# A change to a kernel

A Trainium2 kernel in raw Bass. Each change is traced through the code before it is run; then its result is given, and at the end why.

## The inputs

From the reference program:

~~~python
kernel_name = 'mk_decoder_postln_d1_seqx_r8_4365b9'
~~~

The reference program's inputs, by name, type and shape:

~~~text
x: float32 [8, 128, 128]
ctx_1024: float32 [8, 77, 128]
L0_attn_w_qkv: float32 [128, 3072]
L0_attn_w_conv: float32 [16, 1, 13, 1]
L0_attn_w_fc: float32 [1024, 128]
L0_attn_b_fc: float32 [128]
L0_ffn_gate_w: float32 [128, 8]
L0_ffn_w1: float32 [8, 128, 512]
L0_ffn_b1: float32 [8, 512]
L0_ffn_w2: float32 [8, 512, 128]
L0_ffn_b2: float32 [8, 128]
~~~

## The kernel

This version passes the check below. Parts that the changes do not touch are left out, as marked.

~~~python
from contextlib import ExitStack
import concourse.bass as bass
from concourse import mybir
F32 = mybir.dt.float32
U32 = mybir.dt.uint32
ALU = mybir.AluOpType
ACT = mybir.ActivationFunctionType
AX_X = mybir.AxisListType.X
P = 128
B, N, D = 8, 128, 128
H, DH = 16, 64
M = 32
L = N // M
ITERS = 6
K = 13
S = 77
E, F = 8, 512
FK = F // P
PAIRS = H // 2
HG = H // 4
GROUPS = B * HG
CH = 4
GC = GROUPS // CH
NB = B * N // P + E - 1
EPS = 1e-5
BANK = 512
QKL_BANKS = (6, 7, 0, 1, 4, 5, 6, 7)
WT_BANKS = (4, 5, 0, 1, 6, 7)
GG_VECTOR = (5, 7, 9, 11, 13, 15)
U_VECTOR = (0, 2)
U_SCALAR = (1, 3, 4, 5, 6, 7)
GG_SCALAR = tuple(h for h in range(H) if h not in GG_VECTOR)
ROW = D + 2
NS = 3
LOADS = ((0, 2), (2, 6), (6, NB))
HB = B // 2
DE = D + E
EARLY = 4
XA_BANK = (6, 4)
def cubic_factors():
    r = 4.0
    for _ in range(60):
        r -= (((r - 7) * r + 15) * r - 13) / ((3 * r - 14) * r + 15)
    return r, r - 7, 13 / r
ROOT, QB, QA = cubic_factors()
def program(nc, x, ctx_in, w_qkv, w_conv, w_fc, b_fc, gate_w, w1, b1, w2, b2, out):
    ctx = ExitStack()
    with ctx:
        def sb(name, shape, dtype=F32):
            return ctx.enter_context(nc.sbuf_tensor(name, shape, dtype))
        def sem(name):
            return ctx.enter_context(nc.semaphore(name))
        banks = ctx.enter_context(nc.psum_tensor("banks", [P, 8, BANK], F32))
        bank = [banks[:, i, :] for i in range(8)]
# ... lines 55 to 60 left out
        WT = sb("WT", [P, 3, PAIRS, D])
        wfc = sb("wfc", [P, PAIRS, D])
        NV = sb("NV", [P, H, D])
        qkl = sb("qkl", [P, PAIRS, 2, B * M])
        GG = sb("GG", [P, B, 2, H, M])
# ... lines 66 to 68 left out
        YT = sb("YT", [P, 2, BANK])
        A2 = sb("A2", [P, GROUPS, M])
        A2T = sb("A2T", [P, GROUPS, M])
        V = sb("V", [P, GROUPS, 2, M])
        MM = sb("MM", [P, GROUPS, 2, M])
        GB = sb("GB", [P, GROUPS, M])
# ... lines 75 to 86 left out
        before = sb("before", [P, P])
# ... lines 88 to 100 left out
        CC = gg_flat[:, 0:4096].rearrange("p (b h m) -> p b h m", b=B, h=H)
        U = gg_flat[:, 4096:8192].rearrange("p (b g d) -> p b g d", b=B, g=HG)
        CT = A1[:].rearrange("p b h m -> p (b h m)").rearrange("p (b g n) -> p b g n", b=B, g=HG)
        xTr = GB[:].rearrange("p g m -> p (g m)").rearrange("p (b n) -> p b n", b=B)
        R = E3
# ... lines 106 to 112 left out
        gwc = res[:, D:DE]
        x2e = MM[:].rearrange("p g w m -> p (g w m)")[:, 0:B * ROW].rearrange("p (b c) -> p b c", b=B)
        x2 = x2e[:, :, 0:D]
        b2s = A1[:].rearrange("p b h m -> p (b h m)")[:, 0:E * D].rearrange("p (e d) -> p e d", e=E)
# ... lines 117 to 126 left out
        Q = WT[:].rearrange("p w a d -> p (w a d)")[:, 0:GROUPS * M].rearrange("p (g m) -> p g m", g=GROUPS)
# ... lines 128 to 153 left out
        CT_mm, CT_even, CT_odd = sem("CT_mm"), sem("CT_even"), sem("CT_odd")
        PV_mm, MQ_ready, QM_mm, V_ready = sem("PV_mm"), sem("MQ_ready"), sem("QM_mm"), sem("V_ready")
        U_mm, U_vector, U_scalar = sem("U_mm"), sem("U_vector"), sem("U_scalar")
        attn_mm, var_ready, std_ready, x1_ready = sem("attn_mm"), sem("var_ready"), sem("std_ready"), sem("x1_ready")
# ... lines 158 to 176 left out
        padded = nc.dram_tensor("padded_taps", (H, 2 * P - 1), F32)
        xs_dram = nc.dram_tensor("sorted_tokens", (NB * P, ROW), F32)
        toeplitz = bass.AP(padded, 0, [[1, P], [2 * P - 1, H], [1, N]])
        cols = {}
        at = 0
# ... lines 182 to 193 left out
        def stat(name, lo=0, n=None):
            a, k = cols[name]
            return st[:, a + lo:a + lo + (k if n is None else n)]
        steps = ITERS * CH
        def expert_numbers(engine, lo, hi):
            _, values = nc.values_load_multi_w_load_instructions(expert_u[0:1, lo:hi], engines=[engine], min_val=0,
                                                                 max_val=E - 1)
            return list(values)
        def xa(n):
            return banks[:, XA_BANK[n]:XA_BANK[n] + 2, 0:2 * DE].rearrange("p k (b c) -> p k b c", b=2)
        def xa_of(b):
            return xa(b // HB)[:, b % HB // 2, b % 2, :]
        def slot_rows(t):
            return t.ap().rearrange("(j p) c -> p j c", p=P)
        def GG_stored(h):
            if h in GG_VECTOR:
                return GG_vector, GG_VECTOR.index(h) + 1
            return GG_scalar, GG_SCALAR.index(h) + 1
        def quad(q):
            return slice(M * q, M * (q + 1))
        block = ctx.enter_context(nc.Block())
        @block.sync
# ... lines 216 to 242 left out
        def _(pool):
# ... lines 244 to 275 left out
            for q in range(4):
                eye = ident[quad(q), quad(q)]
                nc.gpsimd.tensor_scalar(eye_a[quad(q), :], eye, QA, None, ALU.mult).then_inc(const_ready, 1)
            pool.wait_ge(const_ready, 1 + E + 4)
            nc.gpsimd.tensor_copy(res[:, 0:D], ident[:]).then_inc(res_ready, 1)
# ... lines 281 to 290 left out
            for b in range(B):
# ... lines 292 to 295 left out
                nc.gpsimd.tensor_tensor(A1[:, b], A1[:, b], stat("rs1", H * b, H).unsqueeze(2)
                                        .broadcast_to([P, H, M]), ALU.mult).then_inc(A1_ready, 1)
            pool.wait_ge(QM_mm, steps)
            nc.gpsimd.memset(xs, 0.0).then_inc(xs_zero, 1)
            pool.wait_ge(counting_ready, 1)
# ... lines 301 to 312 left out
            def deviation(n):
                lo = HB * (n % 2)
                pool.wait_ge(var_ready, n + 1)
                nc.gpsimd.tensor_tensor(stat("rstd", lo, HB), stat("sd", lo, HB), stat("mhalf").broadcast_to([P, HB]),
                                        ALU.pow).then_inc(std_ready, 1)
            def sort_rows(n, lo, hi):
                pool.wait_ge(x2_ready, hi)
                pool.wait_ge(weight_ready, n + 1)
                pool.wait_ge(slot_ready, n + 1)
                for b in range(lo, hi):
                    nc.gpsimd.indirect_dma_start(out=xs_dram.ap(),
                                                 out_offset=bass.IndirectOffsetOnAxis(slot_u[:, b:b + 1], 0),
                                                 in_=x2e[:, b, :], in_offset=None).then_inc(xs_sent, 16)
# ... lines 326 to 328 left out
            pool.wait_ge(number_ready, B)
            sort_rows(0, 0, HB // 2)
            deviation(3)
            sort_rows(0, HB // 2, HB)
            sort_rows(1, HB, B)
            def slot_deviation(j):
                pool.wait_ge(slot_var, j + 1)
                nc.gpsimd.tensor_tensor(stat("rstd", j, 1), stat("sd", j, 1), stat("mhalf"), ALU.pow
                                        ).then_inc(slot_rstd, 1)
            slot_deviation(0)
            for j in range(NB):
                if j + 1 < NB:
                    slot_deviation(j + 1)
                pool.wait_ge(number_ready, B + 1 + sum(j >= lo for lo, _ in LOADS[1:]))
                pool.wait_ge(ys_ready, j + 1)
                nc.gpsimd.indirect_dma_start(out=out.rearrange("b n d -> (b n) d"),
                                             out_offset=bass.IndirectOffsetOnAxis(number_u[:, j:j + 1], 0),
                                             in_=ys[:, j, :], in_offset=None, bounds_check=B * N - 1,
                                             oob_is_err=False).then_inc(rows_sent, 16)
        @block.tensor
        def _(pe):
            mm, tr = nc.tensor.matmul, nc.tensor.transpose
            pe.wait_ge(ident_ready, 1)
            pe.wait_ge(in_x, 16)
            for b in range(B):
                i = tr(bank[b // 4][:, P * (b % 4):P * (b % 4 + 1)], x_sb[:, b, :], ident[:])
                if b % 4 == 3:
                    i.then_inc(xT_mm, 1)
            def weights_transposed(pairs):
                for m in pairs:
                    n = m // 4
                    i = tr(bank[WT_BANKS[n]][:, P * (m % 4):P * (m % 4) + P], wqkv[:, P * m:P * m + P], ident[:])
                if m % 4 == 3:
                    i.then_inc(WT_mm, 1)
            pe.wait_ge(in_wq, 16)
            weights_transposed(range(0, 4))
            weights_transposed(range(4, 8))
            pe.wait_ge(xl_ready, 2)
            pe.wait_ge(in_wk, 16)
            def landmarks(p):
                if p == 2:
                    pe.wait_ge(xT_ready, 2)
                if p == 4:
                    pe.wait_ge(WT_ready, 2)
                if p >= 6:
                    pe.wait_ge(qkl_even if p % 2 == 0 else qkl_odd, 1)
                for w in range(2):
                    i = mm(bank[QKL_BANKS[p]][:, 256 * w:256 * w + 256], wqkv[:, 1024 * w + P * p:1024 * w + P * p + P],
                           xl, start=True, stop=True)
                i.then_inc(qkl_mm, 1)
            def sim2(hg):
                pe.wait_ge(qkl_even, hg + 1)
                pe.wait_ge(qkl_odd, hg + 1)
                for b in range(B):
                    for h in range(4 * hg, 4 * hg + 4):
                        k = slice(DH * (h % 2), DH * (h % 2) + DH)
                        c = ((b % 4) * HG + hg) * M
                        i = mm(bank[2 + b // 4][quad(h % 4), c:c + M], qkl[k, h // 2, 0, M * b:M * b + M],
                               qkl[k, h // 2, 1, M * b:M * b + M], start=True, stop=True)
                    if hg == HG - 1 and b % 4 == 3:
                        i.then_inc(sim2_mm, 1)
            for p in range(PAIRS):
                landmarks(p)
                if p in (3, 5, 7):
                    sim2((p - 3) // 2)
            pe.wait_ge(qkl_even, 2)
            pe.wait_ge(qkl_odd, 2)
            weights_transposed(range(8, 12))
            weights_transposed(range(12, 16))
            sim2(HG - 1)
            pe.wait_ge(in_wv, 16)
            weights_transposed(range(16, 20))
            weights_transposed(range(20, 24))
            pe.wait_ge(WT_ready, 4)
            for h in range(H):
                if h in (2, 3):
                    pe.wait_ge(WT_ready, h + 3)
                if h in (6, 7):
                    pe.wait_ge(sim2_shift, h - 5)
                if h >= 8:
                    pe.wait_ge(*GG_stored(h - 8))
                k = slice(DH * (h % 2), DH * (h % 2) + DH)
                mm(bank[(4 + h) % 8][:, 0:256], WT[k, 0, h // 2, :], qkl[k, h // 2, 1, :], start=True, stop=True)
                mm(bank[(4 + h) % 8][:, 256:512], WT[k, 1, h // 2, :], qkl[k, h // 2, 0, :],
                   start=True, stop=True).then_inc(GG_mm, 1)
            def peaks():
                pe.wait_ge(peak_ready, 1)
                for w in range(2):
                    i = tr(bank[3][0:1, P * w:P * w + P], stat("peak", w, 1), ident[:])
                i.then_inc(peak_mm, 1)
            def scale():
                pe.wait_ge(const_ready, 1)
                pe.wait_ge(cinv_ready, 1)
                mm(bank[3][:, 256:257], ones[:], stat("cinv")[0:1, :], start=True, stop=True).then_inc(c_mm, 1)
            def head_values(n, first, second):
                for p in range(4 * n, 4 * n + 4):
                    for w in range(2):
                        k = slice(DH * w, DH * w + DH)
                        c = P * (p % 4)
                        i = mm(bank[second if w else first][:, c:c + P], WT[k, 2, p, :], wfc[k, p, :],
                               start=True, stop=True)
                i.then_inc(NV_mm, 1)
            def first_contexts():
                for b in range(4):
                    i = tr(bank[0][:, S * b:S * b + S], ctxn[:, b, :], ident[0:S, 0:S])
                i.then_inc(ctxT_mm, 1)
            def small_transposes():
                for b in range(4, B):
                    tr(bank[7][:, S * (b % 4):S * (b % 4) + S], ctxn[:, b, :], ident[0:S, 0:S])
                tr(bank[7][:, 4 * S:4 * S + E * FK], b1n, ident[0:E * FK, 0:E * FK])
                pe.wait_ge(route_const, 3 + 8 + NB + E)
                pe.wait_ge(in_gate, 16)
                mm(bank[7][:, BANK - P - E:BANK - P], ones_pp[:], gw[:], start=True, stop=True)
                mm(bank[7][:, BANK - P:BANK], ones_pp[:], before[:], start=True, stop=True).then_inc(ctxT_mm, 1)
            def squares(n):
                for g in range(16 * n, 16 * n + 16):
                    for q in range(4):
                        t = A2T[quad(q), g, :]
                        i = mm(bank[3 + n][quad(q), M * (g % 16):M * (g % 16) + M], t, t, start=True, stop=True)
                i.then_inc(P0_mm, 1)
            pe.wait_ge(in_wfc, 16)
            pe.wait_ge(*GG_stored(8))
            pe.wait_ge(*GG_stored(11))
            head_values(0, 4, 7)
            pe.wait_ge(in_ctx, 16)
            pe.wait_ge(*GG_stored(12))
            first_contexts()
            pe.wait_ge(GG_scalar, len(GG_SCALAR))
            pe.wait_ge(GG_vector, len(GG_VECTOR))
            pe.wait_ge(xTr_ready, 1)
            for s in range(B + 5):
                if s < B:
                    if s >= 2:
                        pe.wait_ge(sim1_shift, s - 1)
                    mm(bank[1 + s % 2][:], xTr[:, s, :], GG[:, s, 0].rearrange("p h m -> p (h m)"),
                       start=True, stop=True).then_inc(sim1_mm, 1)
                    if s == 0:
                        peaks()
                    if s >= 2:
                        pe.wait_ge(exp3_done, HG * (s - 1))
                    for g in range(HG):
                        i = mm(bank[5 + s % 2][:, N * g:N * g + N], GG[:, s, 1, 4 * g:4 * g + 4].rearrange("p h m -> p (h m)"),
                               xT[:, N * s:N * s + N], start=True, stop=True)
                    i.then_inc(sim3_mm, 1)
                if s == 0:
                    scale()
                    pe.wait_ge(NV_ready, 1)
                    pe.wait_ge(in_b1, 16)
                    small_transposes()
                if s == 1:
                    pe.wait_ge(A2T_ready, 1)
                    pe.wait_ge(c_ready, 1)
                    squares(0)
                if s == 2:
                    pe.wait_ge(ctxT_ready, 1)
                    head_values(1, 0, 4)
                if s == 3:
                    pe.wait_ge(NV_ready, 2)
                    squares(1)
                    pe.wait_ge(b1T_ready, 1)
                if 3 <= s < B + 3:
                    b = s - 3
                    pe.wait_ge(attn3_ready, b + 1)
                    if b >= 1:
                        pe.wait_ge(E3T_ready, b)
                    for g in range(HG):
                        i = tr(bank[7][:, P * g:P * g + P], E3[:, b, g, :], ident[:])
                    i.then_inc(E3T_mm, 1)
                if 4 <= s < B + 4:
                    b = s - 4
                    pe.wait_ge(E3T_ready, b + 1)
                    if b >= 1:
                        pe.wait_ge(YT_ready, b)
                    mm(bank[0][:], x_sb[:, b, :], E3T[:, b % 2, :], start=True, stop=True).then_inc(YT_mm, 1)
                if s >= 5:
                    b = s - 5
                    pe.wait_ge(YT_ready, b + 1)
                    if b < 2:
                        pe.wait_ge(V_ready, 2 * (b + 1))
                    if b >= 2:
                        pe.wait_ge(R_ready, b - 1)
                    for h in range(H):
                        i = mm(bank[3 + b % 2][quad(h % 4), P * (h // 4):P * (h // 4) + P],
                               YT[:, b % 2, M * h:M * h + M], NV[:, h, :], start=True, stop=True)
                    i.then_inc(R_mm, 1)
            def convolution(first):
                for p in range(first, first + 4):
                    if p >= 4:
                        pe.wait_ge(C_even if p % 2 == 0 else C_odd, (p - 4) // 2 + 1)
                    for w in range(2):
                        i = mm(bank[4 + p % 4][:, 256 * w:256 * w + 256], Tt[:, 2 * p + w, :], A1[:, :, 2 * p + w, :],
                               start=True, stop=True)
                    i.then_inc(C_mm, 1)
            pe.wait_ge(W0_ready, 2)
            pe.wait_ge(YT_ready, B)
            pe.wait_ge(sim1_shift, B)
            pe.wait_ge(exp3_done, HG * B)
            pe.wait_ge(R_ready, B - 1)
            pe.wait_ge(in_T, 16)
            pe.wait_ge(A1_ready, B)
            def first_product(c):
                for g in range(GC * c, GC * c + GC):
                    for q in range(4):
                        i = mm(bank[c % 2][quad(q), 64 * (g % GC):64 * (g % GC) + 64], V[quad(q), g, 0, :],
                               V[quad(q), g], start=True, stop=True)
                i.then_inc(PV_mm, 1)
            def second_product(c, last):
                for g in range(GC * c, GC * c + GC):
                    for q in range(4):
                        i = mm(bank[2 + c % 2][quad(q), 64 * (g % GC) + M * last:64 * (g % GC) + 64],
                               Q[quad(q), g, :], MM[quad(q), g, 1 if last else 0:2, :], start=True, stop=True)
                i.then_inc(QM_mm, 1)
            first_product(0)
            first_product(1)
            with pe.Fori(1, ITERS) as r:
                for n in range(CH):
                    pe.wait_ge(V_ready, CH * r + (n - 1))
                    pe.wait_ge(MQ_ready, 2).then_inc(MQ_ready, -2)
                    first_product((n + 2) % CH)
                    second_product(n, False)
            for n in range(CH):
                k = steps - CH + n
                pe.wait_ge(MQ_ready, 2).then_inc(MQ_ready, -2)
                if n < 2:
                    pe.wait_ge(V_ready, k + 3)
                    first_product(n + 2)
                else:
                    if n == 2:
                        pe.wait_ge(R_ready, B)
                    convolution(4 * (n - 2))
                    pe.wait_ge(V_ready, k + 3)
                second_product(n, True)
            pe.wait_ge(C_even, 4)
            pe.wait_ge(C_odd, 4)
            for b in range(B):
                if b >= 4:
                    pe.wait_ge(CT_even if b % 2 == 0 else CT_odd, (b - 4) // 2 + 1)
                for g in range(HG):
                    i = tr(bank[4 + b % 4][:, N * g:N * g + N], CC[:, b, 4 * g:4 * g + 4].rearrange("p h m -> p (h m)"),
                           ident[:])
                i.then_inc(CT_mm, 1)
            def U_stored(b):
                if b in U_VECTOR:
                    return U_vector, U_VECTOR.index(b) + 1
                return U_scalar, U_SCALAR.index(b) + 1
            def values(b):
                if b >= 4:
                    pe.wait_ge(*U_stored(b - 4))
                for g in range(HG):
                    for q in range(4):
                        i = mm(bank[b % 4][quad(q), D * g:D * g + D], V[quad(q), HG * b + g, 1, :],
                               R[quad(q), b, g, :], start=True, stop=True)
                i.then_inc(U_mm, 1)
            def attention_output(b):
                pe.wait_ge(*U_stored(b))
                for g in range(HG):
                    i = mm(bank[4 + b // 4][:, D * (b % 4):D * (b % 4) + D], CT[:, b, g, :], U[:, b, g, :],
                           start=(g == 0), stop=(g == HG - 1))
                if b % 4 == 3:
                    i.then_inc(attn_mm, 1)
            halves = (range(0, B // 2), range(B // 2, B))
            pe.wait_ge(V_ready, steps + CH)
            for b in halves[0]:
                values(b)
            pe.wait_ge(CT_even, 4)
            pe.wait_ge(CT_odd, 4)
            for b in halves[0]:
                attention_output(b)
            for b in halves[1]:
                values(b)
            attention_output(4)
            attention_output(5)
            def transposed(src, ready, n, done):
                for b in halves[n]:
                    pe.wait_ge(ready, b + 1)
                    i = tr(bank[n][:, N * (b % 4):N * (b % 4) + N], src[:, b, :], ident[:])
                i.then_inc(done, 1)
            def context_scores(n):
                pe.wait_ge(x1T_ready, n + 1)
                for b in halves[n]:
                    i = mm(bank[2 + n][0:S, N * (b % 4):N * (b % 4) + N], ctxT[:, b, :], xTn[:, N * b:N * b + N],
                           start=True, stop=True)
                i.then_inc(cs_mm, 1)
            def context_gates():
                pe.wait_ge(ctxT_ready, 2)
                pe.wait_ge(gwc_ready, 1)
                for b in range(B):
                    i = mm(bank[0][0:S, E * b:E * b + E], ctxT[:, b, :], gwc, start=True, stop=True)
                i.then_inc(ctxg_mm, 1)
            def residual(n):
                pe.wait_ge(res_ready, 2)
                for b in halves[n]:
                    at, w = DE * (b % 2), DE * (2 - b % 2)
                    mm(bank[XA_BANK[n] + b % HB // 2][:, at:at + w], xTn[:, N * b:N * b + N], res[:, 0:w],
                       start=(b % 2 == 0), stop=False)
            def context_values(n):
                pe.wait_ge(gx_ready, n + 1)
                pe.wait_ge(ctxe_ready, 1)
                for b in halves[n]:
                    i = mm(xa_of(b), gx[:, b, :], ctxe[:, b, :], start=False, stop=(b % 2 == 1))
                i.then_inc(xa_mm, 1)
            width = (1 + HB) * E
            def earlier_half():
                for b in range(HB):
                    mm(bank[1][:, 0:width], ones_pp[:],
                       stat("gm0", (HB + b) * E, E).unsqueeze(1).broadcast_to([P, 1 + HB, E]), start=(b == 0), stop=False)
                pe.wait_ge(carry_ready, 1)
                mm(bank[1][:, 0:width], ones[:], stat("carry")[0:1, :], start=False, stop=False)
            def ranks(n):
                pe.wait_ge(sel_ready, n + 1)
                mm(bank[n][:, 0:width], before[:], stat(f"gm{n}", HB * E, width), start=(n == 0), stop=False)
                for k in range(1, 1 + HB):
                    i = mm(bank[n][:, 0:width], ones_pp[:], stat(f"gm{n}", (HB - k) * E, width),
                           start=False, stop=(k == HB))
                i.then_inc(rank_mm, 1)
            def sorted_rows(n):
                for b in halves[n]:
                    pe.wait_ge(x2_ready, b + 1)
                    pe.wait_ge(chosen_ready, b + 1)
                    i = mm(bank[3][:, 0:NS * P], x2[:, b, :], chosen[b], start=(b == 0), stop=(b == B - 1))
                if n == 1:
                    i.then_inc(sorted_mm, 1)
            def keep_busy(n):
                for _ in range(n):
                    mm(bank[2][:, 0:P], ones_pp[:], ident[:], start=True, stop=True)
            transposed(x1, x1_ready, 0, x1T_mm)
            attention_output(6)
            attention_output(7)
            context_scores(0)
            context_gates()
            residual(0)
            transposed(x1, x1_ready, 1, x1T_mm)
            context_values(0)
            context_scores(1)
            residual(1)
            ranks(0)
            context_values(1)
            earlier_half()
            keep_busy(5)
            ranks(1)
            keep_busy(3)
            sorted_rows(0)
            keep_busy(4)
            sorted_rows(1)
            def tokens_transposed(j):
                pe.wait_ge(xs_loaded[sum(j >= lo for lo, _ in LOADS[1:])], 16)
                if j >= NS + 2:
                    pe.wait_ge(xsT_ready, j - 1)
                tr(bank[6 + j % 2][:, 0:P], xs[:, j, 0:D], ident[:]).then_inc(xsT_mm, 1)
            pe.wait_ge(expert_ready, 1)
            experts = expert_numbers(mybir.EngineType.PE, 0, EARLY)
            for s in range(NB + 2):
                if NS <= s + 1 < NB:
                    tokens_transposed(s + 1)
                if s < NB:
                    pe.wait_ge(xsT_ready, s + 1)
                    pe.wait_ge(w1b_ready, s + 1)
                    if s >= 3:
                        pe.wait_ge(h_ready, FK * (s - 2))
                    for k in range(FK):
                        i = mm(bank[s % 3][:, P * k:P * k + P], w1b[:, s % 3, P * k:P * k + P], xsT[:, s, :],
                               start=True, stop=True)
                    i.then_inc(up_mm, 1)
                if s == 1:
                    pe.wait_ge(expert_ready, 2)
                if 1 <= s and len(experts) < NB:
                    experts += expert_numbers(mybir.EngineType.PE, len(experts), len(experts) + 1)
                if s >= 2:
                    j = s - 2
                    pe.wait_ge(h_ready, FK * (j + 1))
                    if j >= 2:
                        pe.wait_ge(down_read, j - 1)
                    for k in range(FK):
                        i = mm(bank[4 + j % 2][:, 0:D], hT[:, j % 3, P * k:P * k + P], w2s[:, experts[j], k, :],
                               start=(k == 0), stop=(k == FK - 1))
                    i.then_inc(down_mm, 1)
        @block.scalar
        def _(act):
            for i in range(2):
                act.wait_ge(xl_ready, i + 1)
                nc.scalar.copy(xT[:, BANK * i:BANK * (i + 1)], bank[i][:]).then_inc(xT_ready, 1)
            def weights_transposed(n):
                act.wait_ge(WT_mm, n + 1)
                nc.scalar.copy(WT[:, n // 2, 4 * (n % 2):4 * (n % 2) + 4, :],
                               bank[WT_BANKS[n]][:].rearrange("p (a d) -> p a d", a=4)).then_inc(WT_ready, 1)
            weights_transposed(0)
            weights_transposed(1)
            for p in range(1, PAIRS, 2):
                act.wait_ge(qkl_mm, p + 1)
                nc.scalar.copy(qkl[:, p], bank[QKL_BANKS[p]][:].rearrange("p (w c) -> p w c", w=2)).then_inc(qkl_odd, 1)
            for n in range(2, 6):
                weights_transposed(n)
                if n in (4, 5):
                    i = n - 4
                    act.wait_ge(sim2_shift, i + 1)
                    nc.scalar.activation(A2[:, 16 * i:16 * i + 16], A2[:, 16 * i:16 * i + 16], ACT.Exp,
                                         scale=DH ** -0.5 / L / L).then_inc(sim2_exp, 1)
            for h in GG_SCALAR:
                act.wait_ge(GG_mm, h + 1)
                nc.scalar.copy(GG[:, :, :, h, :].rearrange("p b w m -> p w b m"),
                bank[(4 + h) % 8][:].rearrange("p (w b m) -> p w b m", w=2, b=B)).then_inc(GG_scalar, 1)
            def head_values(n, first, second):
                act.wait_ge(NV_mm, n + 1)
                nc.scalar.copy(NV[:, 8 * n:8 * n + 8:2, :], bank[first][:].rearrange("p (a d) -> p a d", a=4)
                               ).then_inc(ac, 1)
                nc.scalar.copy(NV[:, 8 * n + 1:8 * n + 8:2, :], bank[second][:].rearrange("p (a d) -> p a d", a=4)
                               ).then_inc(NV_ready, 1)
            def contexts(n):
                act.wait_ge(ctxT_mm, n + 1)
                nc.scalar.copy(ctxT[:, 4 * n:4 * n + 4, :],
                               bank[7 * n][:, 0:4 * S].rearrange("p (a s) -> p a s", a=4)).then_inc(ctxT_ready, 1)
            def small_transposes():
                contexts(1)
                nc.scalar.copy(counting[:], bank[7][:, BANK - P:BANK]).then_inc(counting_ready, 1)
                nc.scalar.mul(gwc, bank[7][:, BANK - P - E:BANK - P], -1.0 / D).then_inc(gsum_ready, 1)
                nc.scalar.copy(b1T[:], bank[7][:, 4 * S:4 * S + E * FK]).then_inc(b1T_ready, 1)
            def first_P(n):
                act.wait_ge(P0_mm, n + 1)
                act.wait_ge(c_ready, 1)
                nc.scalar.activation(V[:, 16 * n:16 * n + 16, 0, :],
                                     bank[3 + n][:].rearrange("p (g m) -> p g m", g=16),
                                     ACT.Copy, scale=stat("c")).then_inc(V_ready, 2)
            head_values(0, 4, 7)
            contexts(0)
            for s in range(B + 5):
                if 4 <= s < B + 4:
                    act.wait_ge(YT_mm, s - 3)
                    nc.scalar.copy(YT[:, (s - 4) % 2, :], bank[0][:]).then_inc(YT_ready, 1)
                if s < B:
                    act.wait_ge(sim1_shift, s + 1)
                    nc.scalar.activation(A1[:, s], A1[:, s], ACT.Exp, scale=DH ** -0.5 / L).then_inc(exp1_done, 1)
                    act.wait_ge(max3_ready, s + 1)
# ... lines 761 to 775 left out
            for k in range(steps):
                c, last = k % CH, k >= steps - CH
                if k >= steps - 2:
                    for p in (1, 3) if k == steps - 2 else (5, 7):
                        act.wait_ge(C_mm, p + 1)
                        nc.scalar.copy(CC[:, :, 2 * p:2 * p + 2].rearrange("p b h m -> p h b m"),
                                       bank[4 + p % 4][:].rearrange("p (h b m) -> p h b m", h=2, b=B)
                                       ).then_inc(C_odd, 1)
                act.wait_ge(QM_mm, k + 1)
                ps = bank[2 + c % 2][:].rearrange("p (g w m) -> p g w m", g=GC, w=2)
                if last:
                    nc.scalar.mul(V[:, GC * c:GC * c + GC, 1, :], ps[:, :, 1, :], 0.25).then_inc(V_ready, 1)
                else:
                    nc.scalar.mul(V[:, GC * c:GC * c + GC], ps, 0.25).then_inc(V_ready, 1)
            for b in range(1, B, 2):
                act.wait_ge(CT_mm, b + 1)
                nc.scalar.copy(CT[:, b], bank[4 + b % 4][:].rearrange("p (g n) -> p g n", g=HG)).then_inc(CT_odd, 1)
            def values(b):
                act.wait_ge(U_mm, b + 1)
                nc.scalar.copy(U[:, b], bank[b % 4][:].rearrange("p (g d) -> p g d", g=HG)).then_inc(U_scalar, 1)
            def transposed(n, done, ready):
                act.wait_ge(done, n + 1)
                nc.scalar.copy(xTn[:, BANK * n:BANK * n + BANK], bank[n][:]).then_inc(ready, 1)
            def context_gelu(n):
                act.wait_ge(cs_mm, n + 1)
                nc.scalar.activation(gx[:, 4 * n:4 * n + 4, :], bank[2 + n][0:S, :].rearrange("p (b n) -> p b n", b=4),
                                     ACT.Gelu_apprx_tanh).then_inc(gx_ready, 1)
# ... lines 803 to 807 left out
            def second_norm(n):
                for b in range(HB * n, HB * n + HB):
                    nc.scalar.activation(x2[:, b, :], xa_of(b)[:, 0:D], ACT.Identity, bias=stat("nmr", b, 1),
                                         scale=stat("rstd", b, 1)).then_inc(x2_ready, 1)
            def gate_weights(n):
                act.wait_ge(gate_scaled, n + 1)
                gs = stat("gs", HB * E * n, HB * E)
                nc.scalar.activation(gs, gs, ACT.Exp).then_inc(gate_exp, 1)
# ... lines 816 to 831 left out
            def tokens_transposed(j):
                act.wait_ge(xsT_mm, j - NS + 1)
                nc.scalar.copy(xsT[:, j, :], bank[6 + j % 2][:, 0:P]).then_inc(xsT_ready, 1)
# ... lines 835 to 850 left out
        def _(dve):
            v = nc.vector
            count = [0]
            def step(ins):
                ins.then_inc(ve, 1)
                count[0] += 1
            def settle():
                dve.wait_ge(ve, count[0])
# ... lines 859 to 882 left out
            def GG_copy(h):
                dve.wait_ge(GG_mm, h + 1)
                v.tensor_copy(GG[:, :, :, h, :].rearrange("p b w m -> p w b m"),
                              bank[(4 + h) % 8][:].rearrange("p (w b m) -> p w b m", w=2, b=B)
                              ).then_inc(GG_vector, 1)
# ... lines 888 to 945 left out
            for k in range(steps):
                c, last = k % CH, k >= steps - CH
                g = slice(GC * c, GC * c + GC)
                if k >= CH:
                    dve.wait_ge(V_ready, k + 1)
                else:
                    dve.wait_ge(V_ready, 2 * (c // 2 + 1))
                    dve.wait_ge(W0_ready, c // 2 + 1)
                step(v.scalar_tensor_tensor(out=GB[:, g], in0=V[:, g, 0, :], scalar=QB,
                                            in1=eye_a[:].unsqueeze(1).broadcast_to([P, GC, M]),
                                            op0=ALU.mult, op1=ALU.add))
                dve.wait_ge(PV_mm, k + 1)
                ps = bank[c % 2][:].rearrange("p (g w m) -> p g w m", g=GC, w=2)
                if last:
                    v.scalar_tensor_tensor(out=MM[:, g, 1, :], in0=V[:, g, 1, :], scalar=ROOT, in1=ps[:, :, 1, :],
                                           op0=ALU.mult, op1=ALU.subtract).then_inc(MQ_ready, 1)
                else:
                    v.scalar_tensor_tensor(out=MM[:, g].rearrange("p g w m -> p (g w m)"),
                                           in0=V[:, g].rearrange("p g w m -> p (g w m)"), scalar=ROOT,
                                           in1=bank[c % 2][:], op0=ALU.mult, op1=ALU.subtract).then_inc(MQ_ready, 1)
# ... lines 966 to 977 left out
            def variance(n, rows):
                lo = HB * (n % 2)
                for b in range(lo, lo + HB):
                    step(v.bn_stats(stat("bn", 6 * b, 6), rows(b)))
                settle()
                for b in range(lo, lo + HB):
                    step(v.bn_aggr(stat("mv", 2 * b, 2), stat("bn", 6 * b, 6)))
                settle()
                v.tensor_scalar(stat("sd", lo, HB), mean_var(lo)[:, :, 1], EPS, None, ALU.add).then_inc(var_ready, 1)
            def mean_var(lo):
                return stat("mv", 2 * lo, 2 * HB).rearrange("p (b w) -> p b w", w=2)
            def first_norm(n):
                lo = HB * n
                dve.wait_ge(attn_mm, n + 1)
                step(v.tensor_tensor(y[:, lo:lo + HB, :], xb[:, lo:lo + HB, :],
                                     bank[4 + n][:].rearrange("p (b d) -> p b d", b=HB), ALU.add))
                settle()
                variance(n, lambda b: y[:, b, :])
                dve.wait_ge(std_ready, n + 1)
                for b in range(lo, lo + HB):
                    v.tensor_scalar(x1[:, b, :], y[:, b, :], stat("mv", 2 * b, 1), stat("rstd", b, 1),
                                    ALU.subtract, ALU.mult).then_inc(x1_ready, 1)
            he = [P, HB, E]
            def half(name, n, k=1):
                return stat(name, HB * k * n, HB * k)
            def grid(a):
                return a.rearrange("p (b e) -> p b e", e=E)
            def select(n):
                z = xa(n)[:, :, :, D:DE]
# ... lines 1007 to 1022 left out
            def second_variance(n):
                variance(2 + n, lambda b: xa_of(b)[:, 0:D])
            def shift_and_scale(n):
                dve.wait_ge(std_ready, 3 + n)
                v.tensor_tensor(grid(half("gs", n, E)), grid(half("gp", n, E)),
                                half("rstd", n).unsqueeze(2).broadcast_to(he), ALU.mult).then_inc(gate_scaled, 1)
                v.scalar_tensor_tensor(out=half("nmr", n), in0=mean_var(HB * n)[:, :, 0], scalar=-1.0,
                                       in1=half("rstd", n), op0=ALU.mult, op1=ALU.mult).then_inc(nmr_ready, 1)
            def token_weights(n):
                dve.wait_ge(gate_exp, n + 1)
                step(v.tensor_reduce(half("grs", n), grid(half("gs", n, E)), AX_X, ALU.add))
                settle()
                v.reciprocal(x2e[:, HB * n:HB * n + HB, D], half("grs", n)).then_inc(weight_ready, 1)
# ... lines 1036 to 1038 left out
            def blocks_needed(n, out):
                step(v.tensor_tensor(cmp3, bank[n][:, HB * E:HB * E + E].unsqueeze(2).broadcast_to(ee),
                                     full_at[:].unsqueeze(1).broadcast_to(ee), ALU.is_gt))
                settle()
                step(v.tensor_reduce(stat(out), cmp3, AX_X, ALU.add))
                settle()
                step(v.tensor_tensor(tri, below[:], stat(out).unsqueeze(1).broadcast_to(ee), ALU.mult))
                settle()
            def slots_of(n):
                slots = grid(stat("slots"))
                settle()
                step(v.tensor_tensor(slots, slots, grid(stat(f"gm{n}", HB * E, HB * E)), ALU.mult))
                settle()
                step(v.tensor_reduce(half("slot", n), slots, AX_X, ALU.add))
                settle()
                v.tensor_copy(slot_u[:, HB * n:HB * n + HB], half("slot", n)).then_inc(slot_ready, 1)
# ... lines 1055 to 1087 left out
            def first_experts():
                held = stat("mx1", 0, EARLY * E)[0:1, :].rearrange("p (j e) -> p j e", j=EARLY)
                settle()
                step(v.tensor_tensor(held, stat("cum", 0, E)[0:1, :].unsqueeze(1).broadcast_to([1, EARLY, E]),
                                     block_no[:, 0:EARLY].unsqueeze(2).broadcast_to([1, EARLY, E]), ALU.is_le))
                settle()
                step(v.tensor_reduce(stat("bexp", 0, EARLY)[0:1, :], held, AX_X, ALU.add))
                settle()
                v.tensor_scalar(expert_u[:, 0:EARLY], stat("bexp", 0, EARLY)[0:1, :], float(E - 1), None, ALU.min
                                ).then_inc(expert_ready, 1)
# ... lines 1098 to 1115 left out
            def choose(n):
                for b in range(HB * n, HB * n + HB):
                    v.tensor_scalar(chosen[b], slot_no, stat("slot", b, 1), None, ALU.is_equal).then_inc(chosen_ready, 1)
# ... lines 1119 to 1139 left out
            def first_weights(j):
                v.tensor_copy(w1b[:, j % 3, :], w1s[:, experts[j], :]).then_inc(w1b_ready, 1)
# ... lines 1142 to 1179 left out
INS = ["x", "ctx_1024", "L0_attn_w_qkv", "L0_attn_w_conv", "L0_attn_w_fc", "L0_attn_b_fc", "L0_ffn_gate_w",
       "L0_ffn_w1", "L0_ffn_b1", "L0_ffn_w2", "L0_ffn_b2"]
def kernel(**inputs):
    import numpy as np
    import concourse.bacc as bacc
    from concourse.bass_utils import run_bass_kernel_spmd
    nc = bacc.Bacc("TRN2", target_bir_lowering=False, num_devices=1)
    arrays, args = {}, []
    for name in INS:
        a = np.ascontiguousarray(inputs[name])
        arrays["in_" + name] = a
        args.append(nc.dram_tensor("in_" + name, a.shape, mybir.dt.from_np(a.dtype), kind="ExternalInput").ap())
    args.append(nc.dram_tensor("out_x", (B, N, D), F32, kind="ExternalOutput").ap())
    program(nc, *args)
    r = run_bass_kernel_spmd(nc, [arrays], core_ids=[0])
    return r.results[0]["out_x"]
~~~

## The check

Each version is built for the chip and then run in the instruction-level simulator with its race detector on. The run must end, and the outputs must be finite and agree with the reference within bounds. A version can fail by a data race, a semaphore race, a deadlock, NaN or inf, wrong values, a read of memory that it has not written, or a refusal by the build. The simulator fills memory that was never written with NaN and refuses most reads of bytes that still belong to an earlier tile. The race detector takes semaphore waits and drains, with what follows from them, as order. Queue order serves between TensorE's matmuls and transposes, except in the row-tile case below; on another engine it does not order a compute instruction's write after an earlier compute instruction's read, whatever the distance. It also counts as data races, when nothing orders them, two engines on one PSUM bank and 32-partition quadrant, reads included; two matmuls from different row tiles of one tiling mode into one bank and quadrant; and two Pool instructions in which different Q7 cores both read or both write the same 16 partitions, the cores being counted from each operand's start partition. A wait on an engine's compute instruction covers its earlier compute instructions. Most reads of SBUF or PSUM bytes last written under another tensor's name are refused, padding included.

## Change 1, to the kernel above

~~~diff
--- before.py
+++ after.py
@@ -535,7 +535,8 @@
             def second_product(c, last):
                 for g in range(GC * c, GC * c + GC):
                     for q in range(4):
-                        i = mm(bank[2 + c % 2][quad(q), 64 * (g % GC) + M * last:64 * (g % GC) + 64],
+                        to = (q + (3 if last else 1) * g) % 4
+                        i = mm(bank[2 + c % 2][quad(to), 64 * (g % GC) + M * last:64 * (g % GC) + 64],
                                Q[quad(q), g, :], MM[quad(q), g, 1 if last else 0:2, :], start=True, stop=True)
                 i.then_inc(QM_mm, 1)
             first_product(0)
~~~

### Trace

1. The diff has one hunk, inside `second_product`. It adds `to = (q + (3 if last else 1) * g) % 4` and moves the output from `quad(q)` to `quad(to)` of `bank[2 + c % 2]`. The columns, the operands `Q[quad(q), g, :]` and `MM[quad(q), g, ...]`, `start=True, stop=True`, and the increment of `QM_mm` stay. Banks 2 and 3 are touched; no semaphore, shape or buffer is new.

2. Numbers: `GROUPS = B * HG` = 32, `CH = 4`, `GC` = 8, `steps` = 24. One call emits 8 x 4 = 32 matmuls into one bank. Each contracts 32 partitions starting at 32q, so its row tile is q; its output starts at partition 32·to, so its column tile is `to`. Output columns are 64(g%8) to 64(g%8)+64, or the upper 32 of these in the last round.

3. Are the operands and output legal? Row starts are 0/32/64/96 from SBUF and column starts 0/32/64/96 from PSUM. `(q + g) % 4` never leaves 0..3. The Trainium skill's tensor engine page allows a tile at (32i, 32j) with any such pair, so an off-diagonal tile is a legal position. The widest output ends at column 512, inside the bank. No refusal follows.

4. Does every element ScalarE reads get written? For a fixed g, q -> `to` is a permutation of 0..3, so all four quadrants of that g's columns are filled: g=0 gives 0,1,2,3; g=1 gives 1,2,3,0; g=31 with last (93 mod 4 = 1) gives 1,2,3,0. `nc.scalar.mul(V[:, GC * c:GC * c + GC], ps, 0.25)` reads only written columns. In the last round it reads `ps[:, :, 1, :]`, which is also written.

5. Do the matrices end in the right quadrant? A non-last step moves both halves of `V` for group g by g quadrants. The next `first_product` uses `V[quad(q), g, 0, :]` and `V[quad(q), g]`, both moved alike, and `MM`'s printed ops are partition-wise. There are 5 non-last rounds and one last: 5g + 3g = 8g, which is 0 mod 4. `values` reads `V[quad(q), HG * b + g, 1, :]`, where the product is home again. The lines that write `Q` are left out; on the printed lines, no misplacement is found.

6. Do cross-engine accesses to banks 2 and 3 stay ordered? In the loop the wait is `pe.wait_ge(V_ready, CH * r + (n - 1))`; with k = 4(r-1)+n this is k+3, and after the initial 4 increments it covers ScalarE's read for step k-2, the prior user of that bank. At r=1, n=2 the value is 5: step 0 is drained. ScalarE waits `QM_mm` at k+1, set by the final matmul of the call. In the last round, k=20..23 wait `k + 3` before `second_product`. Moving quadrants inside the same bank does not escape this bank-wide cover.

7. Can two TensorE writes now meet in one bank and quadrant from different row tiles? Before, `quad(q)` took output from row tile q alone. First trip, c=0, bank 2: g=0, q=1 writes quadrant 1 from row tile 32. Three matmuls later, g=1, q=0 has `to` = (0+1)%4 = 1: quadrant 1 of bank 2, from row tile 0. The columns are 0:64 and 64:128, disjoint, but the PSUM page makes a collision a matter of bank x quadrant, not address.

8. Is there an order between those two? The loop body contains only `mm(...)`; `i.then_inc(QM_mm, 1)` comes after all 32, and no `pe.wait_ge` stands inside. TensorE queue order does not serve for writes from different row tiles of one tiling mode into one bank and quadrant: the skill's PSUM page says different row tiles cannot access one bank at the same time and that software must synchronise them; it reports errors or silently wrong sums for such writes otherwise. Nothing closes the question.

9. A middle trip, c=2, g=16 then 17: offsets 0 and 1, the same meeting in bank 2. Last round, c=3, g=24 then 25: 3·24 mod 4 = 0 and 3·25 mod 4 = 3, so g=24, q=3 (row tile 96) and g=25, q=0 (row tile 0) both write quadrant 3 of bank 3. Every call repeats the fault.

10. Weighing: semaphore counts are unchanged, so neither a hang nor a semaphore race arises; the rotations cancel, and all data are written. What remains is unordered writes from different row tiles into one bank and quadrant, met on every schedule at the first `second_product`. The forecast is a reported data race in PSUM.

Verdict before the run: it fails with a data race (chance of passing: 4 in 100).

### Result

The version failed with a data race.

~~~text
PsumBankConflict: PSUM bank conflict (core 0): PE WRITE(banks) and the earlier PE WRITE(banks) both use PSUM bank 2, partitions 32-63, and nothing orders them: the earlier instruction is PE instruction #672 and engine PE is only synchronized with PE instructions through #606. PSUM collision: two Tensor Engine matmuls from different row tiles (stationary operands at SBUF partitions 32 and 0, tiling mode 32x32) write the same PSUM bank quadrant (partitions 32-63 and 32-63) without ordering. The PE array runs different row tiles of one tiling mode concurrently; on trn2 this is NRT error 1004 (PSUM_COLLISION) at 4 or more fp32 columns per matmul and silently wrong sums at 1-2 columns.
Prior Instruction I-1170 :  PE Matmult out=[dt.float32@banks_set+132096:[[4096, 32], [1, 64]]] in=[dt.float32@MM_set+65536:[[2048, 32], [1, 64]], dt.float32@WT_set+98304:[[3072, 32], [1, 32]]] start_tensor_calc=True stop_tensor_calc=True tile_size=(32, 32) tile_position=(32, 32) 
Current Instruction I-1173 :  PE Matmult out=[dt.float32@banks_set+132160:[[4096, 32], [1, 64]]] in=[dt.float32@MM_set+64:[[2048, 32], [1, 64]], dt.float32@WT_set+32:[[3072, 32], [1, 32]]] start_tensor_calc=True stop_tensor_calc=True tile_size=(32, 32) tile_position=(0, 32) 
~~~

## Trying a fix

Step 7 found it: I-1170 is `g` = 0, `q` = 1 at tile (32, 32); I-1173 is `g` = 1, `q` = 0 at (0, 32). Both write bank 2, partitions 32-63. One rotation per chunk keeps each quadrant on one row tile within a call, needing no new wait.

~~~diff
--- before.py
+++ after.py
@@ -536,5 +536,5 @@
                 for g in range(GC * c, GC * c + GC):
                     for q in range(4):
-                        to = (q + (3 if last else 1) * g) % 4
+                        to = (q + (3 if last else 1) * c) % 4
                         i = mm(bank[2 + c % 2][quad(to), 64 * (g % GC) + M * last:64 * (g % GC) + 64],
                                Q[quad(q), g, :], MM[quad(q), g, 1 if last else 0:2, :], start=True, stop=True)
~~~

Within a call, `c` fixes one source row tile per output quadrant, so queue order serves. Chunks `c` and `c + 2` share a bank with other rotations, but the `V_ready` wait at k + 3 covers step k - 2; `values` waits for `steps + CH`. Five steps of c and one of 3c make 8c, so data return home. The main risk is a left-out line of `Q` that crosses quadrants; that looks unlikely. Chance of passing: 91 in 100.

The patched version passed the check.

The pass confirms that one rotation per chunk, with the existing waits, leaves no unordered meeting, and that the values still agree; the patched version was not run on a chip. The patch cures the fault and adds no wait. It gives up the rotation by group: `c` = 0 stays on its own quadrants, and the other chunks turn as a whole.

## Why change 1 failed

The rule that decides is in the Trainium skill's PSUM page and in the message: TensorE queue order does not protect writes from different row tiles of one tiling mode into one bank and quadrant. Before the change, `quad(q)` on both operand and output gave each quadrant a single row tile within a call.

A chip would be harmed: the two reported writes are 64 columns wide, and both sources give error 1004 from 4 columns up (not run here).

The trace in hindsight. The forecast was right. Steps 7 and 8 decided it: they named the pair that the message reports and the missing wait between its writes, and both hold. Step 5 leans on left-out lines that write `Q`. The failing run stopped before its claim that the rotations cancel could be tested; the patched version's agreement with the reference supports that reasoning for rotations by chunk, 5c + 3c = 8c, but does not test the rotation by group.

To carry over. When a change moves the output quadrant of small matmuls, list for each bank and quadrant which row tiles (stationary start partitions) of one tiling mode write it. Two writes from different row tiles of one tiling mode into one bank and quadrant collide unless a wait or an explicit drain between them covers the earlier one, even at disjoint columns on the one TensorE queue.
